# A change to a kernel

A Trainium2 kernel in raw Bass. Each change is traced through the code before it is run; then its result is given, and at the end why.

## The inputs

From the reference program:

~~~python
kernel_name = 'mk_decoder_postln_d2_seqx_r4_9e2a17'
~~~

The reference program's inputs, by name, type and shape:

~~~text
x: float32 [16, 128, 256]
ctx_512: float32 [16, 128, 128]
itok_BxS2xS_0_7: int32 [16, 128, 128]
L0_attn_w_attn: float32 [256, 768]
L0_attn_b_attn: float32 [768]
L0_attn_w_proj: float32 [256, 256]
L0_attn_b_proj: float32 [256]
L0_xattn_proj_in: float32 [8, 512, 256]
L0_xattn_proj_out: float32 [8, 256, 512]
L0_ffn_q_w: float32 [256, 256]
L0_ffn_k_w: float32 [256, 256]
L0_ffn_v_w: float32 [256, 256]
L0_ffn_out_w: float32 [256, 256]
L0_ffn_gate_w: float32 [256, 256]
L0_ffn_gate_b: float32 [256]
L0_ffn_scale_w: float32 [16, 16]
L0_ffn_n1_g: float32 [256]
L0_ffn_n1_b: float32 [256]
L0_ffn_n2_g: float32 [256]
L0_ffn_n2_b: float32 [256]
L0_ffn_moe_gate_w: float32 [256, 8]
L0_ffn_moe_gate_b: float32 [8]
L0_ffn_w1: float32 [8, 256, 512]
L0_ffn_b1: float32 [8, 512]
L0_ffn_ln_g: float32 [8, 512]
L0_ffn_ln_b: float32 [8, 512]
L0_ffn_w2: float32 [8, 512, 256]
L0_ffn_b2: float32 [8, 256]
L0_ffn_res_scale: float32 [8]
L1_attn_w_qkv: float32 [768, 256]
L1_attn_w_out: float32 [256, 256]
L1_attn_b_out: float32 [256]
L1_xattn_Wq: float32 [256, 256]
L1_xattn_bq: float32 [256]
L1_xattn_Wk: float32 [128, 256]
L1_xattn_bk: float32 [256]
L1_xattn_Wv: float32 [128, 256]
L1_xattn_bv: float32 [256]
L1_xattn_Wo: float32 [256, 256]
L1_xattn_bo: float32 [256]
L1_ffn_router_w: float32 [256, 8]
L1_ffn_w_gate: float32 [8, 256, 128]
L1_ffn_w_up: float32 [8, 256, 128]
L1_ffn_w_down: float32 [8, 128, 256]
L1_ffn_ws_gate: float32 [256, 256]
L1_ffn_ws_up: float32 [256, 256]
L1_ffn_ws_down: float32 [256, 256]
~~~

## The kernel

This version passes the check below. Parts that the changes do not touch are left out, as marked.

~~~python
from contextlib import ExitStack
import concourse.bass as bass
import concourse.mybir as mybir
# ... lines 4 to 9 stand in the diff
ACT = mybir.ActivationFunctionType
AX = mybir.AxisListType
P = 128
NB = 16
D = 256
KT = D // P
# ... lines 16 to 20 left out
E = 8
HID = 512
HC = HID // P
F1 = 128
GB = 4
NGR = NB // GB
TOK = NB * P
SLOTS = (TOK + E * (P - 1)) // P
UNITS = E + D // F1
ROW = 2 * D + 4
EPS = 1e-5
BIG = 1e30
CAUSAL, SCALED, ROTARY, CROSS = range(4)
# ... lines 34 to 39 left out
def wait(eng, sem, value):
    if isinstance(value, int) and value <= 0:
        return
    eng.wait_ge(sem, value)
# ... lines 44 to 52 left out
def program(nc, t, out):
    ctx = ExitStack()
    with ctx:
        def sb(name, shape, dt=F32):
            return ctx.enter_context(nc.sbuf_tensor(name, shape, dt))
        def sem(name):
            return ctx.enter_context(nc.semaphore(name))
        def dram(name, shape, dt=F32):
            return nc.dram_tensor(name, shape, dt).ap()
        x1 = dram("x1_dram", [NB, P, D])
        x2 = dram("x2_dram", [NB, P, D])
        xr = dram("xr_dram", [NB, P, D])
        x3_rows = dram("x3_dram", [TOK, D])
# ... lines 66 to 69 left out
        X_IN = [t["x"], x2, x3, x4]
        X_OUT = [x1, xr, x4, x5]
        bank = [ctx.enter_context(nc.psum_tensor(f"bank{i}", [P, 512], F32)) for i in range(8)]
        QKB, VB, OTB, TB = bank[0], bank[1], bank[2], bank[3]
        SB = [bank[4], bank[5]]
        PTB = [bank[6], bank[7]]
# ... lines 76 to 83 stand in the diff
        v = [sb(f"v_{i}", [P, H, HP]) for i in range(2)]
        wqkv = sb("wqkv", [P, 4, KT, 3 * D])
        wo = sb("wo", [P, 4, KT, D])
        gatew = sb("gatew", [P, KT, D])
        bqkv = sb("bqkv", [P, 2, 3 * D])
        bout = sb("bout", [P, 4, D])
        scalew = sb("scalew", [P, D])
# ... lines 91 to 101 stand in the diff
        n2g = sb("n2g", [P, D])
        n2b = sb("n2b", [P, D])
        ones = sb("ones", [P, P])
# ... lines 105 to 113 left out
        x_stored = [sem(f"x_stored_{i}") for i in range(2)]
# ... lines 115 to 141 left out
        passed = sem("passed")
# ... lines 143 to 148 left out
        gated_done = sem("gated_done")
        gatedT_made = sem("gatedT_made")
        gatedT_kept = sem("gatedT_kept")
# ... lines 152 to 171 stand in the diff
        r_logit_made = sem("r_logit_made")
        r_logit_kept = sem("r_logit_kept")
# ... lines 174 to 191 left out
        t_y = sem("t_y")
# ... lines 193 to 213 left out
        f_ln = sem("f_ln")
        f_done = sem("f_done")
# ... lines 216 to 224 stand in the diff
                (n2g[:], t["n2_g"]), (n2b[:], t["n2_b"]), (blog[:], t["b_log"]), (descend[:], t["descend"]), (ascend[:], t["ascend"]),
                (iotas[:].rearrange("p e b -> p (e b)"), t["iotas"]), (slotn[:].rearrange("p s e -> p (s e)"), t["slotn"]),
                (keepmask[:].rearrange("p e b -> p (e b)"), t["keepmask"])]
        LOADED = 16 * (len(consts) + len(rows))
        with nc.Block() as block:
            @block.sync
            def _(sp):
# ... lines 232 to 237 left out
            def _(dve):
                dve.wait_ge(loaded, LOADED)
                dve.tensor_copy(identb[:], ident[:])
                dve.tensor_copy(maskq[:], maskf[:].unsqueeze(1).broadcast_to([P, HG, P]))
            @block.gpsimd
            def _(pool):
                pool.memset(minus_half[:], -0.5).then_inc(init, 1)
# ... lines 245 to 247 left out
                    pool.memset(v[i][:], 0.0).then_inc(init, 1)
                pool.wait_ge(init, 5)
# ... lines 250 to 261 stand in the diff
                return scope.enter_context(nc.sbuf_tensor(f"{name}_{stage}", shape, dt))
            x = [sb(f"x_{i}", [P, D]) for i in range(2)]
# ... lines 264 to 288 left out
            gated = sb("gated", [P, D])
            TL, TR = TB[:, 0:D], TB[:, D:2 * D]
            def attention_sp(sp, stage):
                src, dst = X_IN[stage], X_OUT[stage]
                def load(a):
                    wait(sp, xT_made, a.n - 1)
                    wait(sp, xb_done, a.n - 1)
                    sp.dma_start(x[a.p][:], src[bass.ds(a.b, 1)].rearrange("a p n -> (a p) n")).then_inc(x_loaded[a.p], 16)
                    if stage == CROSS:
                        sp.dma_start(cx[a.p][:], t["ctx"][bass.ds(a.b, 1)].rearrange("a p n -> (a p) n")).then_inc(x_loaded[a.p], 16)
                def store(a):
                    sp.wait_ge(ln_done, a.n + 1)
                    sp.dma_start(dst[bass.ds(a.b, 1)].rearrange("a p n -> (a p) n"), xo[a.p][:]).then_inc(x_stored[a.p], 16)
# ... lines 302 to 459 left out
            def attention_dve(dve, stage):
# ... lines 461 to 568 left out
                def normalise(l):
# ... lines 570 to 572 left out
                    if stage == SCALED:
                        dve.tensor_scalar(tmpb[:, 0:D], y[:], mv[:, 0:1], rstd[:], ALU.subtract, ALU.mult).then_inc(n1_step, 1)
                        dve.wait_ge(n1_step, 2 * l.b + 1)
                        dve.tensor_tensor(tmpb[:, D:2 * D], tmpb[:, 0:D], n1g[:], ALU.mult).then_inc(n1_step, 1)
                        dve.wait_ge(n1_step, 2 * l.b + 2)
                        dve.tensor_tensor(xo[l.p][:], tmpb[:, D:2 * D], n1b[:], ALU.add).then_inc(ln_done, 1)
                    else:
                        dve.tensor_scalar(xo[l.p][:], y[:], mv[:, 0:1], rstd[:], ALU.subtract, ALU.mult).then_inc(ln_done, 1)
# ... lines 581 to 583 left out
            def attention_pool(pool, stage):
                def step(a, c, l):
                    if a:
                        pool.wait_ge(x_loaded[a.p], x_count(a, stage))
                        wait(pool, res_done, a.n - 1)
                        pool.tensor_tensor(xb[a.p][:], x[a.p][:], bout[:, stage, :], ALU.add).then_inc(xb_done, 1)
                    if l:
                        pool.wait_ge(ln_step, 3 * l.n + 3)
                        wait(pool, ln_done, l.n)
                        pool.tensor_tensor(rstd[:], var[:], minus_half[:, 0:1], ALU.pow).then_inc(rstd_done, 1)
                attention_steps(pool, stage, step)
            with nc.Block() as block:
                @block.sync
                def _(sp):
                    attention_sp(sp, stage)
                @block.tensor
                def _(pe):
                    attention_pe(pe, stage)
                @block.scalar
                def _(act):
                    for dst, src in prefetch:
                        act.dma_start(dst[:], src).then_inc(big_loaded, 16)
                    attention_act(act, stage)
                @block.vector
                def _(dve):
                    attention_dve(dve, stage)
                @block.gpsimd
                def _(pool):
# ... lines 612 to 757 stand in the diff
            def sb(name, shape, dt=F32):
                return scope.enter_context(nc.sbuf_tensor(name, shape, dt))
# ... lines 760 to 763 left out
            with nc.Block() as block:
                @block.sync
                def _(sp):
                    def load(g, i):
                        sp.dma_start(xin[i][:], xr[bass.ds(g * GB, GB)].rearrange("b p n -> p b n")).then_inc(r_loaded[i], 16)
                    load(0, 0)
                    load(1, 1)
# ... lines 771 to 775 left out
                def _(pool):
                    pool.memset(fill[:], 0.0).then_inc(r_meta, 1)
                    pool.wait_ge(r_meta, 1)
                    pool.memset(fill[:].bitcast(I32)[:, 2 * D + 1:2 * D + 2], TOK).then_inc(r_meta, 1)
# ... lines 780 to 784 left out
                    pool.iota(meta[:].bitcast(I32)[:, :, 1], pattern=[[P, NB]], base=0, channel_multiplier=1).then_inc(r_meta, 1)
                    pool.wait_ge(filled, 16)
                @block.tensor
                def _(pe):
# ... lines 789 to 804 left out
                def _(act):
# ... lines 806 to 812 left out
                def _(dve):
# ... lines 814 to 826 left out
            flat = lambda a: a[:].rearrange("p a b -> p (a b)")
            over = lambda a: a[:].unsqueeze(2).broadcast_to([P, NB, E])
            down = descend[:].unsqueeze(1).broadcast_to([P, NB, E])
            with nc.Block() as block:
                @block.vector
                def _(dve):
# ... lines 833 to 876 left out
                def _(act):
# ... lines 878 to 880 left out
                def _(pe):
                    pe.wait_ge(r_step, R_ONEHOT)
                    pe.matmul(bank[0][:, 0:E * NB], lower[:], flat(onehot), start=True, stop=True).then_inc(r_rank, 1)
                    pe.matmul(bank[1][:, 0:E * NB], ones[:], flat(onehot), start=True, stop=True).then_inc(r_rank, 1)
            rowt = [sb(f"rowt_{i}", [P, ROW]) for i in range(2)]
            idx = [sb(f"idx_{i}", [P, 1], U32) for i in range(2)]
            with nc.Block() as block:
                @block.sync
                def _(sp):
                    def load(b, i):
                        sp.dma_start(rowt[i][:, 0:D], xr[bass.ds(b, 1)].rearrange("a p n -> (a p) n")).then_inc(row_loaded[i], 16)
                        sp.dma_start(rowt[i][:, D:2 * D], x2[bass.ds(b, 1)].rearrange("a p n -> (a p) n")).then_inc(row_loaded[i], 16)
# ... lines 893 to 899 left out
                def _(dve):
                    def put(b, i):
                        dve.tensor_copy(rowt[i][:, 2 * D:ROW].unsqueeze(1), meta[:, bass.ds(b, 1), :]).then_inc(row_meta, 1)
                        dve.tensor_copy(idx[i][:], posu[:, bass.ds(b, 1)]).then_inc(row_meta, 1)
                    put(0, 0)
                    put(1, 1)
                    with dve.Fori(0, NB // 2 - 1) as j:
                        for u in range(2):
                            dve.wait_ge(row_sent[u], j * 16 + 16)
                            dve.sem_inc(passed, 1)
                            put(j * 2 + (2 + u), u)
                @block.gpsimd
                def _(pool):
                    with pool.Fori(0, NB // 2) as j:
                        for u in range(2):
                            pool.wait_ge(row_loaded[u], j * 32 + 32)
                            pool.wait_ge(row_meta, j * 4 + (2 * u + 2))
                            pool.sem_inc(passed, 1)
                            pool.indirect_dma_start(out=routed[:, :], out_offset=bass.IndirectOffsetOnAxis(ap=idx[u][:, 0:1], axis=0),
                                                    in_=rowt[u][:], in_offset=None).then_inc(row_sent[u], 16)
# ... lines 920 to 926 stand in the diff
            rowt = [sb(f"t_row_{i}", [P, ROW]) for i in range(4)]
            b1t = [sb(f"t_b1_{i}", [P, HID]) for i in range(4)]
            b2t = [sb(f"t_b2_{i}", [P, D]) for i in range(4)]
            part = [sb(f"t_par_{i}", [P, 2 * HC + 1]) for i in range(4)]
            xTt = sb("t_xT", [P, KT, P])
            hb = sb("t_hb", [P, HID])
            hn = [sb(f"t_hn_{i}", [P, HID]) for i in range(2)]
            hT = sb("t_hT", [P, HC, P])
# ... lines 935 to 953 left out
            with nc.Block() as block:
                @block.sync
                def _(sp):
                    def load(n, i, turn):
                        e = sp.value_load(se[0:1, bass.ds(n, 1)], min_val=0, max_val=E - 1)
                        wait(sp, t_end, n * 6 - 21)
                        sp.dma_start(rowt[i][:], routed[bass.ds(n * P, P), :]).then_inc(t_loaded[i], 16)
                        sp.dma_start(b1t[i][:], t["b1"][bass.ds(e, 1)].rearrange("a n -> (a n)").partition_broadcast(P)).then_inc(t_loaded[i], 16)
                        sp.dma_start(b2t[i][:], t["b2"][bass.ds(e, 1)].rearrange("a n -> (a n)").partition_broadcast(P)).then_inc(t_loaded[i], 16)
                        sp.dma_start(part[i][:], t["par"][bass.ds(e, 1)].rearrange("a p n -> (a p) n")).then_inc(t_loaded[i], 16)
# ... lines 964 to 971 left out
                def _(pool):
                    def step(x, a, c, d):
                        if a:
# ... lines 975 to 977 left out
                            pool.tensor_tensor(rs1[:], var1[:], minus_half[:, 0:1], ALU.pow).then_inc(t_rs1, 1)
                        if d:
# ... lines 980 to 982 left out
                            pool.tensor_tensor(rs3[:], var3[:], minus_half[:, 0:1], ALU.pow).then_inc(t_rs3, 1)
                        if c:
                            n, i, turn = c
                            pool.wait_ge(t_y, n * 7 + (Y_C + 7))
                            pool.tensor_tensor(rs2[:], var2[:], minus_half[:, 0:1], ALU.pow).then_inc(t_rs2, 1)
                        if d:
                            n, i, turn = d
                            pool.wait_ge(t_z, n + 1)
                            pool.sem_inc(passed, 1)
                            pool.indirect_dma_start(out=x3_rows[:, :], out_offset=bass.IndirectOffsetOnAxis(
                                ap=token[i][:, 0:1], axis=0), in_=z[i % 2][:], in_offset=None,
                                bounds_check=TOK - 1, oob_is_err=False).then_inc(t_sent[i], 16)
                        if c:
# ... lines 996 to 998 left out
                            pool.tensor_tensor(xpb[:], rowt[i][:, D:2 * D], n2b[:], ALU.add).then_inc(t_xb, 1)
                    steps(pool, step)
                    for i in range(4):
# ... lines 1002 to 1008 stand in the diff
                            e = pe.value_load(se[0:1, bass.ds(n, 1)], min_val=0, max_val=E - 1)
                            pe.wait_ge(t_xT_kept, n + 1)
                            wait(pe, t_h, n * 4 - 7)
                            for k in range(KT):
                                ins = pe.matmul(HB[i % 2][:], xTt[:, k, :], wa[:, k, bass.ds(e, 1), :].rearrange("p a n -> p (a n)"),
                                                start=k == 0, stop=k == KT - 1)
                            ins.then_inc(t_h_made, 1)
                        if c:
                            n, i, turn = c
                            pe.wait_ge(t_hn, n + 1)
                            wait(pe, t_gelu, n * HC - HC)
                            for k in range(HC):
# ... lines 1021 to 1029 left out
                        if c:
                            n, i, turn = c
                            e = pe.value_load(se[0:1, bass.ds(n, 1)], min_val=0, max_val=E - 1)
                            pe.wait_ge(t_gelu, n * HC + HC)
                            wait(pe, t_y, n * 7 + (Y_C - 12))
# ... lines 1035 to 1040 left out
                def _(act):
# ... lines 1042 to 1056 left out
                def _(dve):
# ... lines 1058 to 1068 left out
                    def step(x, a, c, d):
                        if a:
                            n, i, turn = a
                            first = chain(t_h, n * 4)
# ... lines 1073 to 1093 left out
                        if c:
                            n, i, turn = c
                            x1r, wsum = rowt[i][:, 0:D], rowt[i][:, 2 * D:2 * D + 1]
                            dve.tensor_copy(token[i][:], rowt[i][:].bitcast(U32)[:, 2 * D + 1:2 * D + 2]).then_inc(t_y, 1)
# ... lines 1098 to 1108 left out
                        if a:
# ... lines 1110 to 1112 left out
                            dve.tensor_scalar(hn[m % 2][:], hb[:], mvt[:, 0:1], rs1[:], ALU.subtract, ALU.mult).then_inc(t_hn, 1)
                        if c:
                            middle(lambda: dve.bn_stats(st2[:], res[:]))
                        if d:
# ... lines 1117 to 1119 left out
                            dve.tensor_scalar(z[m % 2][:], w3[:], mv3[:, 0:1], rs3[:], ALU.subtract, ALU.mult).then_inc(t_z, 1)
                        if c:
                            middle(lambda: aggregate(mv2, st2))
                            middle(lambda: dve.tensor_scalar(var2[:], mv2[:, 1:2], EPS, None, ALU.add))
# ... lines 1124 to 1130 stand in the diff
            xg = sb("xg", [P, GB, D])
            xres = sb("xres", [P, GB, D])
            xgT = sb("xgT", [P, KT, GB * P])
# ... lines 1134 to 1136 left out
            hid = [sb(f"hid_{i}", [P, GB * P]) for i in range(2)]
            yg = sb("yg", [P, GB, D])
            xog = sb("xog", [P, GB, D])
            stg = sb("stg", [P, GB, 6])
            mvg = sb("mvg", [P, GB, 2])
            varg = sb("varg", [P, GB])
            rstdg = sb("rstdg", [P, GB])
# ... lines 1144 to 1146 left out
            flat = lambda a: a[:].rearrange("p a b -> p (a b)")
# ... lines 1148 to 1151 left out
            with nc.Block() as block:
                @block.sync
                def _(sp):
                    def group(ap, g):
                        return ap[bass.ds(g * GB, GB)].rearrange("b p n -> p b n")
                    def load(g):
                        sp.wait_ge(f_xres, g + 1)
                        sp.wait_ge(f_xT_made, g * KT + KT)
                        sp.dma_start(xg[:], group(x5, g)).then_inc(f_loaded, 16)
                    def store(g):
                        sp.wait_ge(f_done, g * GB + 2 * GB)
                        sp.dma_start(group(out, g), xog[:]).then_inc(f_stored, 16)
                    load(0)
                    with sp.Fori(0, NGR - 1) as g:
                        load(g + 1)
                        store(g)
                    store(NGR - 1)
                    sp.wait_ge(f_stored, 16 * (NGR + 1))
                @block.gpsimd
                def _(pool):
                    with pool.Fori(0, NGR) as g:
                        pool.wait_ge(f_loaded, g * 16 + 16)
                        pool.wait_ge(f_res, g * GB + GB)
                        pool.sem_inc(passed, 1)
# ... lines 1176 to 1184 stand in the diff
                            for i in range(KT):
                                ins = pe.matmul(GBANK[:], w7g[:, i, k, :], xgT[:, i, :], start=i == 0, stop=i == KT - 1)
                            ins.then_inc(f_gate_made, 1)
                            pe.wait_ge(f_hid, g * UNITS + (k + 3))
                            for i in range(KT):
                                ins = pe.matmul(UBANK[:], w7u[:, i, k, :], xgT[:, i, :], start=i == 0, stop=i == KT - 1)
# ... lines 1191 to 1199 left out
                        def out_product(k):
                            if k == 0:
                                pe.wait_ge(f_res, g * GB + GB)
                            pe.wait_ge(f_hid, g * UNITS + (k + 4))
# ... lines 1204 to 1226 left out
                def _(act):
# ... lines 1228 to 1242 left out
                def _(dve):
                    with dve.Fori(0, NGR) as g:
# ... lines 1245 to 1270 left out
                        dve.tensor_scalar(keep[:], drop[:], -1.0, 1.0, ALU.mult, ALU.add).then_inc(f_keep, 1)
# ... lines 1272 to 1274 left out
                        for k in range(UNITS):
                            dve.wait_ge(f_silu, g * UNITS + (k + 2))
                            dve.wait_ge(f_up_made, g * UNITS + (k + 1))
                            dve.wait_ge(f_o_made, g * UNITS + (k + 1))
                            if k < SHARED:
                                dve.tensor_tensor(hid[k % 2][:], UBANK[:], silu[k % 2][:], ALU.mult).then_inc(f_hid, 1)
                            else:
                                dve.tensor_tensor(prod[k % 2][:], UBANK[:], silu[k % 2][:], ALU.mult).then_inc(f_prod, 1)
                                dve.wait_ge(f_prod, g * E + (k - SHARED + 1))
                                dve.wait_ge(f_wB_kept, g * E + (k - SHARED + 2))
                                dve.tensor_tensor(hid[k % 2][:], prod[k % 2][:], wB[k % 2][:], ALU.mult).then_inc(f_hid, 1)
                        dve.wait_ge(f_o_made, g * UNITS + (UNITS + 2))
                        dve.wait_ge(f_xres, g + 2)
                        for b in range(GB):
                            dve.tensor_tensor(yg[:, b, :], bank[b][:, 0:D], xres[:, b, :], ALU.add).then_inc(f_res, 1)
                        for b in range(GB):
                            dve.wait_ge(f_res, g * GB + (b + 1 + GB))
                            dve.bn_stats(stg[:, b, :], yg[:, b, :]).then_inc(f_ln, 1)
                        dve.wait_ge(f_ln, g * 6 + 4)
                        dve.sem_inc(passed, 1)
                        for b in range(GB):
                            ins = dve.bn_aggr(mvg[:, b, :], stg[:, b, :])
                        ins.then_inc(f_ln, 1)
                        dve.wait_ge(f_ln, g * 6 + 5)
                        dve.tensor_scalar(varg[:], mvg[:, :, 1], EPS, None, ALU.add).then_inc(f_ln, 1)
                        dve.wait_ge(f_rstd, g + 1)
                        dve.wait_ge(f_stored, g * 16 + 16)
                        for b in range(GB):
# ... lines 1303 to 1320 stand in the diff
        return w.reshape(w.shape[0] // P, P, w.shape[1]).transpose(1, 0, 2)
    wqkv = np.zeros((P, 4, KT, 3 * D), np.float32)
    wqkv[:, 0] = kt(g["L0_attn_w_attn"])
    for i, n in enumerate(("q", "k", "v")):
# ... lines 1325 to 1331 left out
    masked = np.where(key > query, -BIG, 0.0).astype(np.float32)
    inv_freq = (1.0 / 10000.0 ** (np.arange(0, DK, 2, dtype=np.float32) / DK)).astype(np.float32)
    freqs = np.arange(P, dtype=np.float32)[:, None] * inv_freq[None, :]
    def expert_in(w):
# ... lines 1336 to 1347 stand in the diff
        "w7d": np.concatenate([g["L1_ffn_ws_down"].reshape(D // F1, F1, D), g["L1_ffn_w_down"]]).transpose(1, 0, 2),
        "w7r": kt(g["L1_ffn_router_w"]), "wlog": kt(g["L0_ffn_moe_gate_w"]), "b_log": g["L0_ffn_moe_gate_b"],
        "n2_g": g["L0_ffn_n2_g"], "n2_b": g["L0_ffn_n2_b"],
        "ones": np.ones((P, P), np.float32), "lower": np.triu(np.ones((P, P), np.float32), 1),
# ... lines 1352 to 1355 left out
        "x": g["x"], "ctx": g["ctx_512"], "itok": g["itok_BxS2xS_0_7"],
# ... lines 1357 to 1376 left out
~~~

## The check

Each version is built for the chip and then run in the instruction-level simulator with its race detector on. The run must end, and the outputs must be finite and agree with the reference within bounds. A version can fail by a data race, a semaphore race, a deadlock, NaN or inf, wrong values, a read of memory that it has not written, or a refusal by the build. The simulator fills memory that was never written with NaN and refuses most reads of bytes that still belong to an earlier tile.

## Change 1, to the kernel above

~~~diff
--- before.py
+++ after.py
@@ -4,6 +4,7 @@
 import numpy as np
 F32 = mybir.dt.float32
 BF16 = mybir.dt.bfloat16
+F32R = mybir.dt.float32r
 I32 = mybir.dt.int32
 U32 = mybir.dt.uint32
 ALU = mybir.AluOpType
@@ -76,8 +77,7 @@
         ident = sb("ident", [P, P])
         identb = sb("identb", [P, P], BF16)
         maskq = sb("maskq", [P, HG, P], BF16)
-        maskf = sb("maskf", [P, P])
-        minus_half = sb("minus_half", [P, 4])
+        minus_half = sb("minus_half", [P, NB])
         cosb = sb("cosb", [P, DK // 2])
         sinb = sb("sinb", [P, 2, DK // 2])
         qk = sb("qk", [P, 2, H, HP])
@@ -91,11 +91,6 @@
         gateb = sb("gateb", [P, D])
         n1g = sb("n1g", [P, D])
         n1b = sb("n1b", [P, D])
-        wa = sb("wa", [P, KT, E, HID])
-        wb = sb("wb", [P, E, HC, D])
-        w7g = sb("w7g", [P, KT, UNITS, F1])
-        w7u = sb("w7u", [P, KT, UNITS, F1])
-        w7d = sb("w7d", [P, UNITS, D])
         w7r = sb("w7r", [P, KT, E])
         wlog = sb("wlog", [P, KT, E])
         blog = sb("blog", [P, E])
@@ -152,20 +147,28 @@
         n1_step = sem("n1_step")
         big_loaded = sem("big_loaded")
         e_loaded = sem("e_loaded")
+        e_ctx = sem("e_ctx")
+        e_wloaded = sem("e_wloaded")
         e_stored = sem("e_stored")
         e_xT_made = sem("e_xT_made")
         e_gate_made = sem("e_gate_made")
         e_z_made = sem("e_z_made")
         e_o_made = sem("e_o_made")
-        e_xT_kept = sem("e_xT_kept")
+        e_xTh = sem("e_xTh")
         e_gate_kept = sem("e_gate_kept")
+        e_hi = sem("e_hi")
+        e_xTl = sem("e_xTl")
+        e_itokf = sem("e_itokf")
+        e_number = sem("e_number")
         e_masked = sem("e_masked")
-        e_hid = sem("e_hid")
-        e_res = sem("e_res")
+        e_tmp = sem("e_tmp")
+        e_lo = sem("e_lo")
+        e_acc = sem("e_acc")
         e_ln = sem("e_ln")
-        e_xres = sem("e_xres")
+        e_done = sem("e_done")
+        e_whi = sem("e_whi")
+        e_wlo = sem("e_wlo")
         e_rstd = sem("e_rstd")
-        e_done = sem("e_done")
         r_loaded = [sem(f"r_loaded_{i}") for i in range(2)]
         r_xT_made = sem("r_xT_made")
         r_xT_kept = sem("r_xT_kept")
@@ -216,9 +219,10 @@
         f_xres = sem("f_xres")
         f_rstd = sem("f_rstd")
         rope_step = sem("rope_step")
+        start = ExitStack()
+        maskf = start.enter_context(nc.sbuf_tensor("maskf", [P, P], F32))
         consts = [(ident, t["ident"]), (maskf, t["maskq"]), (cosb, t["cos"]), (sinb, t["sin"]), (wqkv, t["wqkv"]), (wo, t["wo"]), (gatew, t["gatew"]),
                   (wlog, t["wlog"]), (w7r, t["w7r"]), (ones, t["ones"]), (lower, t["lower"])]
-        big = [(wa, t["wa0"]), (wb, t["wb0"]), (w7g, t["w7g"]), (w7u, t["w7u"]), (w7d, t["w7d"])]
         rows = [(bqkv[:, 0, :], t["b_qkv0"]), (bqkv[:, 1, :], t["b_qkv3"]), (bout[:, 0, :], t["b_o0"]),
                 (bout[:, 2, :], t["b_o2"]), (bout[:, 3, :], t["b_o3"]), (scalew[:], t["scale_w"]),
                 (gateb[:], t["gate_b"]), (n1g[:], t["n1_g"]), (n1b[:], t["n1_b"]),
@@ -250,12 +254,13 @@
                 for i in range(2):
                     pool.memset(v[i][:, :, DK:DK + 1], 1.0).then_inc(init, 1)
                 pool.wait_ge(init, 7)
-                for s_, credit in ((x_stored[0], 16), (x_stored[1], 16), (t_y, 14), (e_xres, 1), (e_xT_made, KT), (e_masked, E), (e_res, GB), (e_done, GB), (e_stored, 16),
-                                   (e_gate_kept, 1), (e_xT_kept, 1), (e_hid, 5), (e_o_made, 2), (e_gate_made, 2),
+                for s_, credit in ((x_stored[0], 16), (x_stored[1], 16), (t_y, 14), (e_o_made, 2), (e_gate_made, 2), (e_gate_kept, 1),
+                                   (e_tmp, 2), (e_lo, 2), (e_acc, 8), (e_wlo, 2),
                                    (r_xT_kept, 1), (r_logit_kept, 1), (r_logit_made, 2),
                                    (f_xres, 1), (f_xT_made, KT), (f_res, GB), (f_done, GB), (f_stored, 16), (f_xT_kept, 1), (f_wB_kept, 1),
                                    (f_silu, 1), (f_hid, 3), (f_o_made, 2), (f_logit_made, 1), (f_wB_made, 1), (f_exp, 1)):
                     pool.sem_inc(s_, credit)
+        start.close()
         def attention(stage, prefetch):
             scope = ExitStack()
             def sb(name, shape, dt=F32):
@@ -612,146 +617,208 @@
                     attention_pool(pool, stage)
             scope.close()
         R_ONEHOT, R_DIFF = 12, 13
-        Y_C = 14
-        MASK_C, GATE_C, HID_C, O_C = 2, 1, 5, 2
+        Y_C, O_C, GATE_C, KEPT_C, TMP_C, LO_C, ACC_C, WLO_C = 14, 2, 2, 1, 2, 2, 8, 2
+        STEP = 2 * NGR
         def experts0():
             scope = ExitStack()
             def sb(name, shape, dt=F32):
                 return scope.enter_context(nc.sbuf_tensor(name, shape, dt))
-            xg = sb("xg", [P, GB, D])
-            xres = sb("xres", [P, GB, D])
-            xgT = sb("xgT", [P, KT, GB * P])
-            ctxg = sb("ctxg", [P, GB, P])
-            itokg = sb("itokg", [P, GB, P], I32)
+            acc = sb("acc", [P, NB, D])
+            xTh, xTl = (sb(f"xT_{n}", [P, KT, TOK], F32R) for n in ("high", "low"))
+            ctxs = sb("ctxs", [P, TOK])
+            itok = sb("itok", [P, TOK], I32)
+            itokf = itok[:].bitcast(F32)
+            number = [sb(f"number_{i}", [P, 1]) for i in range(2)]
+            w_raw = sb("w_raw", [P, KT * HID])
+            wah, wal = ([sb(f"wa_{n}_{i}", [P, KT, HID], F32R) for i in range(2)] for n in ("high", "low"))
+            wbh, wbl = ([sb(f"wb_{n}_{i}", [P, HC, D], F32R) for i in range(2)] for n in ("high", "low"))
             masked = [sb(f"masked_{i}", [P, GB * P]) for i in range(2)]
             gateB = [sb(f"gateB_{i}", [P, GB * P]) for i in range(2)]
-            hid = [sb(f"hid_{i}", [P, HC, GB * P]) for i in range(2)]
-            yg = sb("yg", [P, GB, D])
-            xog = sb("xog", [P, GB, D])
-            stg = sb("stg", [P, GB, 6])
-            mvg = sb("mvg", [P, GB, 2])
-            varg = sb("varg", [P, GB])
-            rstdg = sb("rstdg", [P, GB])
-            def group(ap, g):
-                return ap[bass.ds(g * GB, GB)].rearrange("b p n -> p b n")
+            hidden = [sb(f"hidden_{i}", [P, GB * P]) for i in range(2)]
+            hidh, hidl = ([sb(f"hid_{n}_{i}", [P, HC, GB * P], F32R) for i in range(2)] for n in ("high", "low"))
+            stg = sb("stg", [P, NB, 6])
+            mvg = sb("mvg", [P, NB, 2])
+            varg = sb("varg", [P, NB])
+            rstdg = sb("rstdg", [P, NB])
+            def cols(g):
+                return slice(g * GB * P, (g + 1) * GB * P)
+            def flat(a):
+                return a.rearrange("p a b -> p (a b)")
             with nc.Block() as block:
                 @block.sync
                 def _(sp):
-                    def load(g):
-                        sp.wait_ge(e_xres, g + 1)
-                        sp.wait_ge(e_xT_made, g * KT + KT)
-                        sp.dma_start(xg[:], group(x1, g)).then_inc(e_loaded, 16)
-                        sp.wait_ge(e_masked, g * E + E)
-                        sp.dma_start(ctxg[:], group(t["ctx"], g)).then_inc(e_loaded, 16)
-                        sp.dma_start(itokg[:], group(t["itok"], g)).then_inc(e_loaded, 16)
-                    def store(g):
-                        sp.wait_ge(e_done, g * GB + 2 * GB)
-                        sp.dma_start(group(x2, g), xog[:]).then_inc(e_stored, 16)
+                    for g in range(NGR):
+                        sp.dma_start(acc[:, g * GB:(g + 1) * GB, :], x1[g * GB:(g + 1) * GB].rearrange("b p n -> p b n")).then_inc(e_loaded, 16)
+                    def load(e):
+                        for i, w in enumerate(("wa0", "wb0")):
+                            sp.wait_ge(e_wlo, e * 2 + (i + WLO_C))
+                            sp.dma_start(w_raw[:], t[w][bass.ds(e, 1)].rearrange("a p n -> (a p) n")).then_inc(e_wloaded, 16)
                     load(0)
-                    with sp.Fori(0, NGR - 1) as g:
-                        load(g + 1)
-                        store(g)
-                    store(NGR - 1)
-                    sp.wait_ge(e_stored, 16 * (NGR + 1))
+                    sp.dma_start(ctxs[:].rearrange("p (b n) -> p b n", b=NB), t["ctx"].rearrange("b p n -> p b n")).then_inc(e_ctx, 16)
+                    sp.dma_start(itok[:].rearrange("p (b n) -> p b n", b=NB), t["itok"].rearrange("b p n -> p b n")).then_inc(e_ctx, 16)
+                    with sp.Fori(0, E - 1) as e:
+                        load(e + 1)
+                    for g in range(NGR):
+                        sp.wait_ge(e_done, (g + 1) * GB)
+                        sp.dma_start(x2[g * GB:(g + 1) * GB].rearrange("b p n -> p b n"), acc[:, g * GB:(g + 1) * GB, :]).then_inc(e_stored, 16)
+                    sp.wait_ge(e_stored, 16 * NGR)
                 @block.gpsimd
                 def _(pool):
-                    with pool.Fori(0, NGR) as g:
-                        pool.wait_ge(e_loaded, g * 48 + 48)
-                        pool.wait_ge(e_res, g * GB + GB)
-                        pool.sem_inc(passed, 1)
-                        pool.tensor_copy(xres[:], xg[:]).then_inc(e_xres, 1)
-                        pool.wait_ge(e_ln, g * 6 + 6)
-                        pool.wait_ge(e_done, g * GB + GB)
-                        pool.tensor_tensor(rstdg[:], varg[:], minus_half[:], ALU.pow).then_inc(e_rstd, 1)
+                    def split(e, i, last):
+                        pool.wait_ge(e_o_made, last)
+                        for k, (high, low) in enumerate(((wah, wal), (wbh, wbl))):
+                            pool.wait_ge(e_wloaded, e * 32 + (16 * k + 16))
+                            pool.sem_inc(passed, 1)
+                            pool.tensor_copy(flat(high[i][:]), w_raw[:]).then_inc(e_whi, 1)
+                            pool.wait_ge(e_whi, e * 2 + (k + 1))
+                            pool.tensor_tensor(flat(low[i][:]), w_raw[:], flat(high[i][:].bitcast(F32)), ALU.subtract).then_inc(e_wlo, 1)
+                    split(0, 0, O_C)
+                    with pool.Fori(0, E // 2 - 1) as j:
+                        for u in range(2):
+                            split(j * 2 + (u + 1), 1 - u, j * STEP + (u * NGR + O_C))
+                    split(E - 1, 1, (E - 2) * NGR + O_C)
+                    pool.wait_ge(e_ln, 2 * NB + 1)
+                    pool.tensor_tensor(rstdg[:], varg[:], minus_half[:], ALU.pow).then_inc(e_rstd, 1)
                 @block.tensor
                 def _(pe):
-                    pe.wait_ge(big_loaded, 16 * len(big))
-                    with pe.Fori(0, NGR) as g:
-                        def gates(e):
-                            pe.wait_ge(e_masked, g * E + (E + e + 1))
-                            pe.wait_ge(e_gate_kept, g * E + (e + 1))
-                            pe.matmul(bank[6][:], ones[:], masked[e % 2][:], start=True, stop=True).then_inc(e_gate_made, 1)
-                        def first(e):
+                    def gates(m, i):
+                        pe.wait_ge(e_masked, m + 1)
+                        pe.wait_ge(e_gate_kept, m + 1)
+                        pe.matmul(bank[6][:], ones[:], masked[i % 2][:], start=True, stop=True).then_inc(e_gate_made, 1)
+                    def first(m, e, i):
+                        u, g = i // NGR, i % NGR
+                        if g == 0:
+                            pe.wait_ge(e_whi, e * 2 + 2)
+                            pe.wait_ge(e_wlo, e * 2 + (2 + WLO_C))
+                        for c in range(HC):
+                            z = bank[4 + c % 2]
+                            pe.wait_ge(e_tmp, m * HC + (c - 1 + TMP_C))
+                            w = slice(c * P, (c + 1) * P)
+                            for k in range(KT):
+                                pe.matmul(z[:], wah[u][:, k, w], xTh[:, k, cols(g)], start=k == 0, stop=False)
+                                pe.matmul(z[:], wah[u][:, k, w], xTl[:, k, cols(g)], start=False, stop=False)
+                                ins = pe.matmul(z[:], wal[u][:, k, w], xTh[:, k, cols(g)], start=False, stop=k == KT - 1)
+                            ins.then_inc(e_z_made, 1)
+                    def second(m, i):
+                        u = i // NGR
+                        pe.wait_ge(e_hi, m * HC + HC)
+                        pe.wait_ge(e_lo, m * HC + (HC + LO_C))
+                        pe.wait_ge(e_acc, m * 2 + (ACC_C - 2))
+                        for b in range(GB):
+                            o = bank[2 * (i % 2) + b // 2][:, (b % 2) * D:(b % 2 + 1) * D]
+                            w = slice(b * P, (b + 1) * P)
                             for c in range(HC):
-                                z = bank[4 + c % 2]
-                                pe.wait_ge(e_hid, g * (E * HC) + (e * HC + c - 1 + HID_C))
-                                for k in range(KT):
-                                    ins = pe.matmul(z[:], wa[:, k, e, c * P:(c + 1) * P], xgT[:, k, :], start=k == 0, stop=k == KT - 1)
-                                ins.then_inc(e_z_made, 1)
-                        def second(e):
-                            if e == 0:
-                                pe.wait_ge(e_res, g * GB + GB)
-                            pe.wait_ge(e_hid, g * (E * HC) + (e * HC + HC + HID_C))
+                                pe.matmul(o, hidh[i % 2][:, c, w], wbh[u][:, c, :], start=c == 0, stop=False)
+                                pe.matmul(o, hidh[i % 2][:, c, w], wbl[u][:, c, :], start=False, stop=False)
+                                ins = pe.matmul(o, hidl[i % 2][:, c, w], wbh[u][:, c, :], start=False, stop=c == HC - 1)
+                        ins.then_inc(e_o_made, 1)
+                    for g in range(NGR):
+                        pe.wait_ge(e_loaded, 16 * (g + 1))
+                        for k in range(KT):
+                            n = g * KT + k
+                            wait(pe, e_xTl, n - 3)
                             for b in range(GB):
-                                for c in range(HC):
-                                    ins = pe.matmul(bank[b][:, 0:D], hid[e % 2][:, c, b * P:(b + 1) * P], wb[:, e, c, :],
-                                                    start=e == 0 and c == 0, stop=e == E - 1 and c == HC - 1)
-                            ins.then_inc(e_o_made, 1)
-                        pe.wait_ge(e_loaded, g * 48 + 48)
-                        for k in range(KT):
-                            pe.wait_ge(e_xT_kept, g * KT + (k + 1))
-                            for b in range(GB):
-                                ins = pe.transpose(bank[7][:, b * P:(b + 1) * P], xg[:, b, k * P:(k + 1) * P], ident[:])
+                                ins = pe.transpose(bank[n % 4][:, b * P:(b + 1) * P], acc[:, g * GB + b, k * P:(k + 1) * P], ident[:])
                             ins.then_inc(e_xT_made, 1)
-                        gates(0)
-                        pe.wait_ge(e_xT_kept, g * KT + (KT + 1))
-                        for e in range(E):
-                            first(e)
-                            if e + 1 < E:
-                                gates(e + 1)
-                            if e:
-                                second(e - 1)
-                        second(E - 1)
+                    gates(0, 0)
+                    pe.wait_ge(e_xTl, KT * NGR)
+                    with pe.Fori(0, E // 2) as j:
+                        for i in range(STEP):
+                            m = j * STEP + i
+                            first(m, j * 2 + i // NGR, i)
+                            gates(m + 1, i + 1)
+                            if i:
+                                second(j * STEP + (i - 1), i - 1)
+                        second(j * STEP + (STEP - 1), STEP - 1)
                 @block.scalar
                 def _(act):
-                    with act.Fori(0, NGR) as g:
-                        for k in range(KT):
-                            act.wait_ge(e_xT_made, g * KT + (k + 1 + KT))
-                            act.wait_ge(e_o_made, g * E + O_C)
-                            act.copy(xgT[:, k, :], bank[7][:]).then_inc(e_xT_kept, 1)
-                        for e in range(E):
-                            act.wait_ge(e_gate_made, g * E + (e + 1 + MASK_C))
-                            act.wait_ge(e_hid, g * (E * HC) + (e * HC - HC + HID_C))
-                            act.copy(gateB[e % 2][:], bank[6][:]).then_inc(e_gate_kept, 1)
+                    def keep_gates(m, i):
+                        act.wait_ge(e_gate_made, m + (1 + GATE_C))
+                        act.wait_ge(e_tmp, m * HC + (TMP_C - HC))
+                        act.copy(gateB[i % 2][:], bank[6][:]).then_inc(e_gate_kept, 1)
+                    for n in range(KT * NGR):
+                        act.wait_ge(e_xT_made, n + 1)
+                        act.copy(xTh[:, n % KT, cols(n // KT)], bank[n % 4][:]).then_inc(e_xTh, 1)
+                    act.wait_ge(e_gate_made, 1 + GATE_C)
+                    act.copy(gateB[0][:], bank[6][:]).then_inc(e_gate_kept, 1)
+                    with act.Fori(0, E // 2) as j:
+                        for i in range(STEP):
+                            m = j * STEP + i
+                            act.wait_ge(e_o_made, m + (O_C - 1))
+                            for c in range(HC):
+                                act.wait_ge(e_tmp, m * HC + (c + 1 + TMP_C))
+                                act.copy(hidh[i % 2][:, c, :], hidden[c % 2][:]).then_inc(e_hi, 1)
+                            keep_gates(m + 1, i + 1)
                 @block.vector
                 def _(dve):
-                    with dve.Fori(0, NGR) as g:
-                        def mask(e):
-                            if e == 0:
-                                dve.wait_ge(e_loaded, g * 48 + 48)
-                            dve.wait_ge(e_gate_made, g * E + (e - 1 + MASK_C))
-                            dve.scalar_tensor_tensor(masked[e % 2][:], itokg[:].rearrange("p b s -> p (b s)"), float(e),
-                                                     ctxg[:].rearrange("p b s -> p (b s)"), ALU.is_equal, ALU.mult).then_inc(e_masked, 1)
-                        mask(0)
-                        mask(1)
-                        for e in range(E):
-                            dve.wait_ge(e_gate_kept, g * E + (e + 1 + GATE_C))
-                            dve.wait_ge(e_o_made, g * E + (e - 1 + O_C))
-                            for c in range(HC):
-                                dve.wait_ge(e_z_made, g * (E * HC) + (e * HC + c + 1))
-                                dve.scalar_tensor_tensor(hid[e % 2][:, c, :], bank[4 + c % 2][:], 0.0, gateB[e % 2][:],
-                                                         ALU.max, ALU.mult).then_inc(e_hid, 1)
-                            if e + 2 < E:
-                                mask(e + 2)
-                        dve.wait_ge(e_o_made, g * E + (E + O_C))
-                        dve.wait_ge(e_xres, g + 2)
-                        for b in range(GB):
-                            dve.tensor_tensor(yg[:, b, :], bank[b][:, 0:D], xres[:, b, :], ALU.add).then_inc(e_res, 1)
-                        for b in range(GB):
-                            dve.wait_ge(e_res, g * GB + (b + 1 + GB))
-                            dve.bn_stats(stg[:, b, :], yg[:, b, :]).then_inc(e_ln, 1)
-                        dve.wait_ge(e_ln, g * 6 + 4)
-                        dve.sem_inc(passed, 1)
-                        for b in range(GB):
-                            ins = dve.bn_aggr(mvg[:, b, :], stg[:, b, :])
-                        ins.then_inc(e_ln, 1)
-                        dve.wait_ge(e_ln, g * 6 + 5)
-                        dve.tensor_scalar(varg[:], mvg[:, :, 1], EPS, None, ALU.add).then_inc(e_ln, 1)
-                        dve.wait_ge(e_rstd, g + 1)
-                        dve.wait_ge(e_stored, g * 16 + 16)
-                        for b in range(GB):
-                            dve.tensor_scalar(xog[:, b, :], yg[:, b, :], mvg[:, b, 0:1], rstdg[:, b:b + 1],
-                                              ALU.subtract, ALU.mult).then_inc(e_done, 1)
+                    def mask(m, i):
+                        u, g = i // NGR % 2, i % NGR
+                        dve.wait_ge(e_gate_made, m + (GATE_C - 1))
+                        dve.scalar_tensor_tensor(masked[i % 2][:], itokf[:, cols(g)], number[u][:], ctxs[:, cols(g)],
+                                                 ALU.is_equal, ALU.mult).then_inc(e_masked, 1)
+                    def gated(m, i, c):
+                        dve.wait_ge(e_z_made, m * HC + (c + 1))
+                        dve.wait_ge(e_lo, m * HC + (c - 1 + LO_C))
+                        dve.scalar_tensor_tensor(hidden[c % 2][:], bank[4 + c % 2][:], 0.0, gateB[i % 2][:],
+                                                 ALU.max, ALU.mult).then_inc(e_tmp, 1)
+                    def low(m, i, c):
+                        dve.wait_ge(e_hi, m * HC + (c + 1))
+                        dve.tensor_tensor(hidl[i % 2][:, c, :], hidden[c % 2][:], hidh[i % 2][:, c, :].bitcast(F32), ALU.subtract).then_inc(e_lo, 1)
+                    def add(m, i, h):
+                        if h == 0:
+                            dve.wait_ge(e_o_made, m + (1 + O_C))
+                            dve.wait_ge(e_acc, m * 2 + (ACC_C - 6))
+                        b = i % NGR * GB + 2 * h
+                        dve.tensor_tensor(flat(acc[:, b:b + 2, :]), flat(acc[:, b:b + 2, :]), bank[2 * (i % 2) + h][:], ALU.add).then_inc(e_acc, 1)
+                    for u in range(2):
+                        dve.memset(number[u][:], float(u)).then_inc(e_number, 1)
+                    for n in range(KT * NGR):
+                        dve.wait_ge(e_xTh, n + 1)
+                        dve.tensor_tensor(xTl[:, n % KT, cols(n // KT)], bank[n % 4][:], xTh[:, n % KT, cols(n // KT)].bitcast(F32),
+                                          ALU.subtract).then_inc(e_xTl, 1)
+                    dve.wait_ge(e_ctx, 32)
+                    dve.tensor_copy(itokf, itok[:]).then_inc(e_itokf, 1)
+                    dve.wait_ge(e_itokf, 1)
+                    dve.wait_ge(e_number, 2)
+                    mask(0, 0)
+                    with dve.Fori(0, E // 2) as j:
+                        for i in range(STEP):
+                            m = j * STEP + i
+                            dve.wait_ge(e_gate_kept, m + (1 + KEPT_C))
+                            dve.wait_ge(e_o_made, m + (O_C - 1))
+                            gated(m, i, 0)
+                            gated(m, i, 1)
+                            low(m, i, 0)
+                            if i >= 2:
+                                add(j * STEP + (i - 2), i - 2, 0)
+                            gated(m, i, 2)
+                            low(m, i, 1)
+                            if i >= 2:
+                                add(j * STEP + (i - 2), i - 2, 1)
+                            gated(m, i, 3)
+                            low(m, i, 2)
+                            if (i + 1) % NGR == 0:
+                                dve.wait_ge(e_number, j * 2 + ((i + 1) // NGR + 1))
+                            mask(m + 1, i + 1)
+                            low(m, i, 3)
+                            if i % NGR == 2:
+                                dve.wait_ge(e_masked, m + 2)
+                                dve.tensor_scalar(number[i // NGR][:], number[i // NGR][:], 2.0, None, ALU.add).then_inc(e_number, 1)
+                        for i in (STEP - 2, STEP - 1):
+                            for h in range(2):
+                                add(j * STEP + i, i, h)
+                    dve.wait_ge(e_acc, E * NGR * 2 + ACC_C)
+                    for b in range(NB):
+                        dve.bn_stats(stg[:, b, :], acc[:, b, :]).then_inc(e_ln, 1)
+                    dve.wait_ge(e_ln, NB)
+                    for b in range(NB):
+                        dve.bn_aggr(mvg[:, b, :], stg[:, b, :]).then_inc(e_ln, 1)
+                    dve.wait_ge(e_ln, 2 * NB)
+                    dve.tensor_scalar(varg[:], mvg[:, :, 1], EPS, None, ALU.add).then_inc(e_ln, 1)
+                    dve.wait_ge(e_rstd, 1)
+                    for b in range(NB):
+                        dve.tensor_scalar(acc[:, b, :], acc[:, b, :], mvg[:, b, 0:1], rstdg[:, b:b + 1],
+                                          ALU.subtract, ALU.mult).then_inc(e_done, 1)
             scope.close()
         def routing(posu, meta, se):
             scope = ExitStack()
@@ -920,7 +987,7 @@
                     for i in range(2):
                         pool.wait_ge(row_sent[i], 16 * (NB // 2))
             scope.close()
-        def slots(se):
+        def slots(se, wa, wb):
             scope = ExitStack()
             def sb(name, shape, dt=F32):
                 return scope.enter_context(nc.sbuf_tensor(name, shape, dt))
@@ -1002,7 +1069,7 @@
                         pool.wait_ge(t_sent[i], 16 * ((SLOTS - 1 - i) // 4 + 1))
                 @block.tensor
                 def _(pe):
-                    pe.wait_ge(big_loaded, 16 * (len(big) + 2))
+                    pe.wait_ge(big_loaded, 16 * 2)
                     def step(x, a, c, d):
                         if a:
                             n, i, turn = a
@@ -1124,7 +1191,7 @@
                     steps(dve, step)
             scope.close()
         ROUTER = 19
-        def experts1():
+        def experts1(w7g, w7u, w7d):
             scope = ExitStack()
             def sb(name, shape, dt=F32):
                 return scope.enter_context(nc.sbuf_tensor("f_" + name, shape, dt))
@@ -1176,9 +1243,10 @@
                         pool.tensor_copy(xres[:], xg[:]).then_inc(f_xres, 1)
                         pool.wait_ge(f_ln, g * 6 + 6)
                         pool.wait_ge(f_done, g * GB + GB)
-                        pool.tensor_tensor(rstdg[:], varg[:], minus_half[:], ALU.pow).then_inc(f_rstd, 1)
+                        pool.tensor_tensor(rstdg[:], varg[:], minus_half[:, 0:GB], ALU.pow).then_inc(f_rstd, 1)
                 @block.tensor
                 def _(pe):
+                    pe.wait_ge(big_loaded, 16 * 5)
                     with pe.Fori(0, NGR) as g:
                         def in_products(k):
                             pe.wait_ge(f_silu, g * UNITS + (k + 1))
@@ -1303,18 +1371,23 @@
                             dve.tensor_scalar(xog[:, b, :], yg[:, b, :], mvg[:, b, 0:1], rstdg[:, b:b + 1],
                                               ALU.subtract, ALU.mult).then_inc(f_done, 1)
             scope.close()
-        attention(CAUSAL, big)
+        attention(CAUSAL, [])
         experts0()
-        attention(SCALED, [(wa, t["wa1"]), (wb, t["wb1"])])
         with ExitStack() as scope:
+            wa = scope.enter_context(nc.sbuf_tensor("wa", [P, KT, E, HID], F32))
+            wb = scope.enter_context(nc.sbuf_tensor("wb", [P, E, HC, D], F32))
             posu = scope.enter_context(nc.sbuf_tensor("posu", [P, NB], U32))
             meta = scope.enter_context(nc.sbuf_tensor("meta", [P, NB, ROW - 2 * D], F32))
             se = scope.enter_context(nc.sbuf_tensor("se", [P, SLOTS], I32))
+            attention(SCALED, [(wa, t["wa1"]), (wb, t["wb1"])])
             routing(posu, meta, se)
-            slots(se)
+            slots(se, wa, wb)
         attention(ROTARY, [])
-        attention(CROSS, [])
-        experts1()
+        with ExitStack() as scope:
+            w7g, w7u = (scope.enter_context(nc.sbuf_tensor(n, [P, KT, UNITS, F1], F32)) for n in ("w7g", "w7u"))
+            w7d = scope.enter_context(nc.sbuf_tensor("w7d", [P, UNITS, D], F32))
+            attention(CROSS, [(w7g, t["w7g"]), (w7u, t["w7u"]), (w7d, t["w7d"])])
+            experts1(w7g, w7u, w7d)
 def host_layout(inputs):
     g = {k: np.asarray(a) for k, a in inputs.items()}
     def kt(w):
@@ -1336,12 +1409,14 @@
         return w.reshape(w.shape[0], -1, P, w.shape[2]).transpose(2, 1, 0, 3)
     def expert_out(w):
         return w.reshape(w.shape[0], -1, P, w.shape[2]).transpose(2, 0, 1, 3)
+    def by_expert(w):
+        return w.reshape(w.shape[0], -1, P, w.shape[2]).transpose(0, 2, 1, 3).reshape(w.shape[0], P, -1)
     def shared_in(w):
         return w.reshape(D, D // F1, F1).transpose(1, 0, 2)
     par = np.concatenate([g["L0_ffn_ln_g"].reshape(E, HC, P).transpose(0, 2, 1), g["L0_ffn_ln_b"].reshape(E, HC, P).transpose(0, 2, 1),
                           np.broadcast_to(g["L0_ffn_res_scale"][:, None, None], (E, P, 1))], 2)
     t = {
-        "wa0": expert_in(g["L0_xattn_proj_in"].transpose(0, 2, 1)), "wb0": expert_out(g["L0_xattn_proj_out"].transpose(0, 2, 1)),
+        "wa0": by_expert(g["L0_xattn_proj_in"].transpose(0, 2, 1)), "wb0": by_expert(g["L0_xattn_proj_out"].transpose(0, 2, 1)),
         "wa1": expert_in(g["L0_ffn_w1"]), "wb1": expert_out(g["L0_ffn_w2"]), "b1": g["L0_ffn_b1"], "b2": g["L0_ffn_b2"], "par": par,
         "w7g": expert_in(np.concatenate([shared_in(g["L1_ffn_ws_gate"]), g["L1_ffn_w_gate"]])),
         "w7u": expert_in(np.concatenate([shared_in(g["L1_ffn_ws_up"]), g["L1_ffn_w_up"]])),
~~~

### Trace

1. The diff, in order.
   - Header: adds F32R; `minus_half` becomes [P, NB]; `maskf` moves to a short scope `start`; the resident `wa`, `wb`, `w7*` go.
   - Semaphores: twelve `e_*` names are new and four removed, with new credits.
   - `experts0`: rewritten expert by expert. All rows sit in `acc`, operands are split into high and low F32R, and banks 0-3 hold transposes and then outputs, 4-5 first products, 6 gates.
   - `slots`, `experts1`: take weights as arguments, with new `big_loaded` counts.
   - Driver: scopes `wa`/`wb` and `w7*`.
   - Host: `by_expert`.

2. Space in `experts0`, bytes per partition: `acc` 16384, `xTh`/`xTl` 32768, `ctxs` and `itok` 16384, `w_raw` 4096, split weights 32768, `masked`/`gateB`/`hidden` 12288, `hidh`/`hidl` 32768, small tiles about 650. The sum is about 148100. Before, the resident weights took 32768 + 32768 + 3 × 10240 = 96256 and the old scope about 49.7 KB, near 146 KB in all. Growth is about 2 KB; the persistent tiles left out prevent a full total. No shortage shows.

3. `maskf` is read only by the printed `dve.tensor_copy(maskq[:], maskf[:]...)` in the first block, and `start.close()` follows that block. Its printed use ends in time.

4. Prefetch counts. CAUSAL passes `[]`, SCALED two DMAs, CROSS three. `slots` waits `16 * 2` and `experts1` waits `16 * 5`, each the whole total issued by then, so every contributing DMA has landed. `minus_half[:, 0:GB]` matches `rstdg` there.

5. Weight loading. `load(0)` waits `e_wlo` 2 (credit 2), then 3, so the second DMA into `w_raw` follows the first low split. Pool waits `e_wloaded` 16, then 32, and one DMA is in flight at a time. The low subtraction waits `e_whi`, hence `e_wlo` implies both reads of `w_raw` are over. Host shape: [E, P, 1024] for both, matching KT*HID = HC*D = 1024.

6. Split buffers. `split(j * 2 + (u + 1), 1 - u, j * STEP + (u * NGR + O_C))`: expert 2 goes to buffer 0 at j=0, u=1, waiting for four second products, all of expert 0. The last, expert 7, waits 24, experts 0 to 5. The weights are free each time.

7. Input rows. SP issues four DMAs in a Python loop: `sp.dma_start(acc[:, g * GB:(g + 1) * GB, :], ...).then_inc(e_loaded, 16)`, with no wait between them. PE does `pe.wait_ge(e_loaded, 16 * (g + 1))` and then transposes group g. Can the wait for 16 be met by something other than DMA 0? Four DMAs are in flight on the one semaphore. The Trainium skill's DMA page says that a DMA counts as many engine completions, that completion is not FIFO per issuing engine, and that with two DMAs sharing a semaphore a wait for 16·(k+1) can pass before DMA k has landed because DMA k+1's completions fill the count. So 16 can consist of increments from DMA 1, 2 or 3 while part of `acc[:, 0:4, :]` is unwritten. The waits for 32 and 48 have the same fault; only 64 is a full total.

8. Does another line order these? SP's next wait is `e_wlo` 2, already credited, and it comes after all four starts. PE's `e_xTl` wait concerns the banks. Before PE's first transpose nothing but that `e_loaded` wait covers `acc`. No line closes it. The printed passing code differs: `r_loaded[i]`, `row_loaded[i]` and `t_loaded[i]` are one per slot and waited by the slot's total, while `f_loaded` has a single load outstanding because `load` waits `f_xres` and `f_xT_made`.

9. The other multi-DMA counters: `e_ctx` has two DMAs and one wait for 32, the total. `e_stored` has four and one wait for 64. Neither has a partial wait.

10. Transposes: n = 0..7 use bank n % 4; PE waits `e_xTl` n-3, so n=4 needs one low part finished, freeing bank 0. DVE reads the bank only after `e_xTh` n+1, so ACT and DVE do not collide. `first` follows `e_xTl` 8.

11. Steady state at step m. `first` waits `e_tmp` 4m+c+1 with credit 2: chunk c reuses its bank after chunk c-2 is gated. `gated` waits `e_lo` 4m+c+1, freeing `hidden[c % 2]`. ACT's `hidh` and DVE's `hidl` wait `e_o_made` m+1, second products through m-2 complete. `second` waits `e_acc` 2m+6, adds through m-2, freeing its bank pair. The two column halves of a bank are accumulated one group after the other, so the second start clears only bits no longer needed.

12. Could it deadlock? At m=0, `gates(1)` needs `mask(1)`, which DVE issues after `gated(0, 3)` and `low(0, 2)`, both fed by `first(0)` and ACT. `add(i-2)` at step i needs `second(m-2)`, which PE issues after `gates(m)`, whose mask came at step m-1. At the last i=7, DVE's closing adds need `second(STEP-1)`, issued before PE's next trip. No cycle appears.

13. Expert numbers: two memsets give `e_number` 2. At i=2 number[0] grows after mask 3 is done; at i=7 the wait is 2j+3, exactly that update. At i=3 the wait is 2j+2, the previous trip's number[1]. The final `gates(32)` uses number 8, matches nothing, and is unused.

14. Operands: matmuls pair F32R with F32R, Pool touches only SBUF, and `itokf` overlays `itok` exactly, read only after `e_itokf`. No refusal shows.

15. Weighing. Steps 2 to 6 and 9 to 14 give no failure. Step 7 is a partial wait on a semaphore shared by four outstanding DMAs, present in the program on every schedule. The same weakness also leaves the read of `acc` unordered, but the wait itself comes first: different increments can meet it. The forecast is a semaphore race on `e_loaded`.

Verdict before the run: it fails with a semaphore race (chance of passing: 9 in 100).

### Result

The version failed with a semaphore race.

~~~text
SemaphoreRace: PE (I-1723) waits for semaphore $146 e_loaded >= 16, which can be met by SP (I-1587) (incremented it to 16) and also by SP (I-1590) (incremented it to 64): on hardware the wait may pass after either.
~~~

## Trying a fix

Step 7 found this fault. I-1723 is PE's wait for 16 on `e_loaded`; SP's I-1587 and I-1590 are the first and last of the four unspaced loads, reaching 16 and 64. The repair here counts only the full total of 64: one wait before the transposes, with no new semaphore.

~~~diff
--- before.py
+++ after.py
@@ -713,6 +713,6 @@
                                 ins = pe.matmul(o, hidl[i % 2][:, c, w], wbh[u][:, c, :], start=False, stop=c == HC - 1)
                         ins.then_inc(e_o_made, 1)
+                    pe.wait_ge(e_loaded, 16 * NGR)
                     for g in range(NGR):
-                        pe.wait_ge(e_loaded, 16 * (g + 1))
                         for k in range(KT):
                             n = g * KT + k
~~~

Four loads give exactly 64, so no subset can meet the single wait, and every byte of `acc` has landed before PE reads it. DVE's adds follow through `e_o_made`. SP issues all four loads without waiting on PE, so no cycle arises, and no space or semaphore is added. The other partial counts printed take every load outstanding on their semaphore. What remains is a second fault in the rewritten pipeline, or the numerics of the split operands, which this race hid. Chance of passing: 80 in 100.

The patched version passed the check.

The run confirms that the full count of 64 removes the race and that no further fault of the rewrite shows in the check; the patched version was not run on a chip. The patch removes the fault but adds more order than needed: group 0's transposes now wait for all four loads, which gives up the overlap with the later three.

## Why change 1 failed

Where DMAs share a semaphore, a wait for at least a count is safe only where each increment that it leaves out is ordered after the wait or after the increments that it counts. Here the four loads have no such order, so of PE's counts only 64 is safe. The Trainium skill's page on DMA gives the ground that step 7 uses. Before the change `experts0` waited `g * 48 + 48`, that total, because `load` waited `e_xres` and `e_xT_made`.

A chip can read stale data here: that page reports stale partitions in one test program on trn2 in which DMAs in flight shared a semaphore. This kernel on a chip: not run.

The trace in hindsight. Step 7 decided it, with step 8 finding no other wait that covers `acc`.

Step 2 says "about 49.7 KB" for the old scope. Recounted, its tiles are 49152 bytes plus 160 bytes of small ones, 49312. With the weights that makes 145568, so the growth to about 148100 is about 2.5 KB; it is about 2 KB only when the 512 bytes of `maskf` released by `start.close()` are counted too. The conclusion of step 2 is unchanged.

Step 8 rests partly on left-out lines: the waits on `r_loaded` and `t_loaded` are not printed, so "waited by the slot's total" is shown only for `row_loaded`.

Step 14 says that the matmuls pair F32R with F32R. That holds for the first and second products; the matmul in `gates` pairs `ones` with `masked`, both F32. Its conclusion is unchanged.

The unordered read of `acc` named in step 15 is absent from the patched version. Its pass also settles, for the checker, the doubts on space, deadlock and operands in steps 2, 12 and 14.

To carry over. Where several DMAs share a semaphore and a wait counts only some of their increments, check that each increment left out is ordered after the wait or after the increments that the wait counts; otherwise a later DMA can fill an earlier one's count.
